# A change to a kernel

A Trainium2 kernel in raw Bass. Each change is traced through the code before it is run; then its result is given, and at the end why.

## The inputs

From the reference program:

~~~python
kernel_name = 'mk_seq_preln_d1_jaxref_r4_6a69b6'
~~~

The reference program's inputs, by name, type and shape:

~~~text
L0_attn_x: float32 [2, 1024, 512]
L0_attn_w_qkv: float32 [512, 1536]
L0_attn_w_out: float32 [512, 512]
L0_attn_decay_param: float32 [16]
L0_ffn_gate_w: float32 [512, 8]
L0_ffn_w_gate: float32 [8, 512, 352]
L0_ffn_w_up: float32 [8, 512, 352]
L0_ffn_w_down: float32 [8, 352, 512]
L0_ffn_sw_gate: float32 [512, 704]
L0_ffn_sw_up: float32 [512, 704]
L0_ffn_sw_down: float32 [704, 512]
~~~

## The kernel

This version passes the check below. Parts that the changes do not touch are left out, as marked.

~~~python
from contextlib import ExitStack
import concourse.bass as bass
from concourse import mybir
P = 128
F32 = mybir.dt.float32
F32R = mybir.dt.float32r
F16 = mybir.dt.float16
BF16 = mybir.dt.bfloat16
I32 = mybir.dt.int32
U32 = mybir.dt.uint32
ALU = mybir.AluOpType
ACT = mybir.ActivationFunctionType
# ... lines 13 to 18 left out
def preln_decay_attention_moe(nc, x, w_qkv, w_out, decay, gate_w, w_gate, w_up, w_down,
                              sw_gate, sw_up, sw_down, out):
    B, S, D = x.shape
    T = B * S
# ... lines 23 to 25 left out
    KC = D // P
    NT = T // P
    BLK = 512
    TPB = BLK // P
    NB = T // BLK
# ... lines 31 to 33 left out
    FC = (F + P - 1) // P
# ... lines 35 to 43 left out
    with ExitStack() as ctx:
        def sb(name, shape, dt=F32, stack=ctx):
            return stack.enter_context(nc.sbuf_tensor(name, shape, dt))
        def psum(name, shape, dt=F32, stack=ctx):
            return stack.enter_context(nc.psum_tensor(name, shape, dt))
# ... lines 49 to 87 left out
        wo_h = asb("wo_h", [P, KC, D], F32R)
        wo_l = asb("wo_l", [P, KC, D], F32R)
# ... lines 90 to 114 left out
        at_l = asb("at_l", [P, 2, KC, BLK], F32R)
        den = asb("den", [P, BLK])
        at_h = asb("at_h", [P, KC, BLK], F32R)
# ... lines 118 to 189 left out
        turn = psum("turn", [P, KC, P], stack=pa)
        RING = 5
        ring = [psum(f"ring{i}", [P, BLK], stack=pa) for i in range(RING)]
        ps_den = psum("ps_den", [P, BLK], stack=pa)
# ... lines 194 to 204 left out
        names = """wk0 wk1 wk2 wk3 wk4 wk5 wk6 wk7 w_in0 w_in1 w_in2 w_hi w_lo consts dec_in dec_e dec_1 dec_ok gw_in
            xl0 xl1 xs0 xs1 stat1 var1 veps1 rstd1 xn1 turned1 hi1 lo1 k_mm v_mm q_mm k_act q_act
            phik_s kv_s sk_s skv_s carry_s phiq_s qk_s num_s den_mm den_max rden_s ex_mm a_s ah_s
            al_s out_mm xr0 xr1 x2_s stat2 var2 veps2 rstd2_s norm2_s hi2_s xn2_s xg0 xg1 gw_sq_s gw_mm gw_set
# ... lines 209 to 214 left out
        blocks = range(NB)
        chunks = range(KC)
# ... lines 217 to 228 left out
        shared_raw = [shared[:, GAP + at:GAP + at + (DN if m // HALVES == 2 else GU)]
                      for m, at in enumerate(shared_at[:-1])] + [last_raw[:, :]]
        shared_done = [shared[:, at:at + raw.shape[1]].bitcast(F16) for at, raw in zip(shared_at, shared_raw)]
        assert shared_at[-1] + GAP == HALVES * EXPERT
        pieces = [(E, m // HALVES, m % HALVES, raw, done) for m, (raw, done) in enumerate(zip(shared_raw, shared_done))]
        SHARED_PIECES = len(pieces)
        pieces += [(e, kind, 0, routed_raw[:, e, at:at + n], routed_done[:, e, 2 * at:2 * (at + n)])
                   for e in range(E) for kind, (at, n) in enumerate(((GATE_AT, GU), (UP_AT, GU), (DOWN_AT, DN)))]
# ... lines 237 to 261 left out
        def turned_x(t):
            return ps_den[:, :].rearrange("p (k q) -> p k q", k=KC) if t < TPB and t % 2 else turn[:, :, :]
        NORM_STEP = 1
        SPLIT_STEP = 9
        assert NT * 2 * E <= 512 and NORM_STEP + SHARED_PIECES < 2 * KC < SPLIT_STEP <= NB * KC - SHARED_PIECES
# ... lines 267 to 270 left out
        release = []
        def bank(eng, freed_by, value):
            m = len(release)
            if m >= RING:
                eng.wait_ge(*release[m - RING])
            release.append((s[freed_by], value))
            return ring[m % RING]
# ... lines 278 to 293 left out
        def _(pe):
            def split_product(ps, pairs):
                steps = []
                for (ah, al), (bh, bl) in pairs:
                    steps += [(ah, bh), (ah, bl), (al, bh)]
                for i, (a, b) in enumerate(steps):
                    ins = pe.matmul(ps, a, b, start=(i == 0), stop=(i == len(steps) - 1))
                return ins
            def column_norms(m):
                w = pieces[m][3]
                pe.wait_ge(s["fold_s"], m + 1)
                if m:
                    pe.wait_ge(s["max_s"], m)
                n = w.shape[1] // 4
                for k in range(2):
                    ins = pe.matmul(norms_of(m), ones_h[:, :], squares[:, k * n:(k + 1) * n],
                                    start=(k == 0), stop=(k == 1))
                ins.then_inc(s["norm_mm"], 1)
            turned = []
            def turn_free():
                if turned:
                    pe.wait_ge(*turned[-1])
            def turn_x1(t):
                pe.wait_ge(s["xn1"], t + 1)
                if t >= TPB:
                    turn_free()
                elif t >= 2:
                    pe.wait_ge(s["lo1"], t - 1)
                turned.append((s["lo1"], t + 1))
                for k in chunks:
                    ins = pe.transpose(turned_x(t)[:, k, :], xn[:, k * P:(k + 1) * P], ident[:, :])
                ins.then_inc(s["turned1"], 1)
            def gate_norms():
                pe.wait_ge(s["over_0"], 1)
                pe.wait_ge(s["gw_sq_s"], 1)
                pe.matmul(ps_gate[:, 0:KC * E], ones_h[:, :], gw_sq[:, :], start=True, stop=True).then_inc(s["gw_mm"], 1)
            def project(n, c, z):
                if n == 0 and c == 0:
                    pe.wait_ge(s["w_lo"], KC * {1: 1, 2: 2, 0: 3}[z])
                i = n * KC + c
                name, freed = {0: ("q", "q_act"), 1: ("k", "k_act"), 2: ("v", "kv_s")}[z]
                items[(n, c, name)] = len(release)
                ps = bank(pe, freed, i + 1)
                pairs = []
                for k in chunks:
                    cols = slice(z * D + c * P, z * D + (c + 1) * P)
                    pairs.append(((wq_h[:, k, cols], wq_l[:, k, cols]), (xnT_h[:, n % 2, k, :], xnT_l[:, n % 2, k, :])))
                split_product(ps[:, :], pairs).then_inc(s[name + "_mm"], 1)
            def sum_heads(n, c):
                i = n * KC + c
                if i == 1:
                    pe.wait_ge(s["consts"], 2)
                pe.wait_ge(s["qk_s"], i + 1)
                if n and c == 1:
                    pe.wait_ge(s["den_max"], n)
# ... lines 349 to 360 stand in the diff
                    pe.wait_ge(s["a_s"], (NB - 1) * KC + c + 1)
                return ps
            def expand(n):
                pe.wait_ge(s["rden_s"], n + 1)
                for c in chunks:
                    if n < NB - 1:
                        items[(n, c, "ex")] = len(release)
                        ps = bank(pe, "a_s", n * KC + c + 1)
                    else:
                        ps = last_bank(c, "a_s", 0)
                    rows = slice(DH * c, DH * (c + 1))
# ... lines 372 to 378 stand in the diff
                    items[(n, j, "out")] = len(release)
                    ps = bank(pe, "x2_s", n * TPB + j + 1)
# ... lines 381 to 388 stand in the diff
                    pe.wait_ge(s["max_s"], SHARED_PIECES)
                pe.wait_ge(*tile_sem("xg", t))
                xg = xg_even if t % 2 == 0 else xg_odd
                at = 2 * E * t
                for k in chunks:
                    pe.matmul(ps_gate[:, at:at + 2 * E], xg[:, k, :], gw_hl[:, k, :], start=(k == 0), stop=False)
                for k in chunks:
                    ins = pe.matmul(ps_gate[:, at:at + E], xg[:, KC + k, :], gw_hl[:, k, 0:E], start=False,
                                    stop=(k == KC - 1))
                ins.then_inc(s["gate_mm"], 1)
            x_halves = lambda b: [xT[:, b, h * KC:(h + 1) * KC] for h in range(2)]
            def product(ps, a, w, n, start, stop):
                steps = [(i, j, k) for k in range(n) for i, j in ((0, 0), (0, 1), (1, 0))]
                for q, (i, j, k) in enumerate(steps):
                    ins = pe.matmul(ps, a[i][:, k, :], w(j, k), start=(start and q == 0),
                                    stop=(stop and q == len(steps) - 1))
                return ins
            def gate_product(u, t, tb, w, first=False):
                pe.wait_ge(s[f"xin{tb}"], 8 * (t - tb) + 16)
                if not first:
                    pe.wait_ge(s["silu_s"], u)
                product(ps_g[:, 0:F], x_halves(tb), w, KC, True, True).then_inc(s["g_mm"], 1)
            def up_product(u, tb, w, first=False):
                if not first:
                    pe.wait_ge(s["hid_s"], u)
                product(ps_u[:, 0:F], x_halves(tb), w, KC, True, True).then_inc(s["u_mm"], 1)
            def turn_hidden(u, first=False):
                pe.wait_ge(s["hid_s"], u + 1)
                if not first:
                    pe.wait_ge(s["hidT_s"], u)
                for c, col in enumerate(FCOL):
                    ins = pe.transpose(turn_h[:, c, :], hid[:, col:col + P], ident[:, :])
                ins.then_inc(s["turned_h"], 1)
            def down_product(u, t, w, start, stop, first=False):
                pe.wait_ge(s["hidT_s"], u + 1)
                if start and not first:
                    pe.wait_ge(s["y_s"], t)
                ins = product(ps_y[:, :], [hidT[:, h] for h in range(2)], w, FC, start, stop)
                if stop:
                    ins.then_inc(s["y_mm"], 1)
            halfword = lambda w, j, n, at, m: w[:, j * n + at:j * n + at + m]
            def shared_gu(kind, half):
                def chunk(j, k):
                    at = (k % 2) * HALVES * F + half * F
                    return halfword(shared_done[HALVES * kind + k // 2], j, GU, at, F)
                return chunk
            def shared_unit(half):
                return shared_gu(0, half), shared_gu(1, half)
            def shared_down(half):
                return lambda j, c: halfword(shared_done[HALVES * 2 + half], j, DN, c * D, D)
            def routed_unit(r):
# ... lines 440 to 457 left out
            for n in blocks:
                def before(step, *args):
                    if n:
                        step(n - 1, *args)
                def logits_of(j):
                    if n >= 2:
                        gate((n - 2) * TPB + j)
                def norm_step(i):
                    if 0 <= i - 1 - NORM_STEP < SHARED_PIECES:
                        column_norms(i - 1 - NORM_STEP)
                def next_x(j):
                    if n + 1 < NB:
                        turn_x1((n + 1) * TPB + j)
                pe.wait_ge(s["lo1"], (n + 1) * TPB)
                project(n, 0, K)
                before(sum_heads, KC - 1)
                project(n, 0, V)
                norm_step(n * KC)
                project(n, 0, Q)
                project(n, 1, K)
                if n == 0:
                    gate_norms()
                logits_of(0)
                project(n, 1, V)
                norm_step(n * KC + 1)
                before(expand)
                project(n, 1, Q)
                logits_of(1)
                project(n, 2, K)
                next_x(0)
                project(n, 2, V)
                logits_of(2)
                sum_heads(n, 1)
                norm_step(n * KC + 2)
                next_x(1)
                project(n, 2, Q)
                next_x(2)
                logits_of(3)
                before(output, 0)
                project(n, 3, K)
                next_x(3)
                before(output, 1)
                project(n, 3, V)
                norm_step(n * KC + 3)
                before(output, 2)
                project(n, 3, Q)
                before(output, 3)
            ring_use = lambda b: max(m for m in range(len(release)) if m % RING == b)
            before_last = (NB - 2) * TPB
            last = (NB - 1) * TPB
            sum_heads(NB - 1, KC - 1)
            pe.wait_ge(s["split_s"], SHARED_PIECES)
            pe.wait_ge(*release[ring_use(0)])
            gate_w, up_w = shared_unit(0)
            gate_product(0, 0, 0, gate_w, True)
# ... lines 513 to 532 stand in the diff
                t, half = u // 2, u % 2
                t_next = (u + 1) // 2
                if u + 1 < HALVES * NT:
                    gate_w, up_w = shared_unit(1 - half)
                else:
                    pe.wait_ge(s["split_s"], len(pieces) - 1)
                    pe.wait_ge(s["tables_s"], 1)
                    gate_w, up_w = routed_unit(0)
                gate_product(u + 1, t_next, t_next % 2, gate_w)
                turn_hidden(u)
                up_product(u + 1, t_next % 2, up_w)
                if u == 1:
                    gate(last + 1)
                if u == 2:
                    gate(last + 2)
                    gate(last + 3)
                if norm_unit(u - 1) is not None:
                    column_norms(norm_unit(u - 1))
                if u == RANK_UNIT:
                    rank_tokens()
                for m in table_choices(u - 1):
                    table_product(m, start=m == 0, stop=m == TOPK * NT - 1)
                down_product(u, t, shared_down(half), half == 0, half == 1, t == 0)
            def job_step(r, b, ahead=2):
                u = HALVES * NT + r
                if ahead >= 1:
                    gate_w, up_w = routed_unit(r + 1)
                    gate_product(u + 1, NT + r + 1, 1 - b, gate_w)
                turn_hidden(u)
                if ahead >= 1:
                    up_product(u + 1, 1 - b, up_w)
                e = pe.value_load(job_e[0:1, bass.ds(r, 1)], min_val=0, max_val=E - 1)
                down_product(u, NT + r, lambda j, c: routed_done[:, e, down_at(j, c):down_at(j, c) + D], True, True)
            pe.wait_ge(s["split_s"], len(pieces))
            with pe.Fori(0, (JOBS - 3) // 2) as i:
                job_step(2 * i, 0)
                job_step(2 * i + 1, 1)
            job_step(JOBS - 3, 0)
            job_step(JOBS - 2, 1, ahead=1)
            job_step(JOBS - 1, 0, ahead=0)
        @block.sync
        def _(sp):
            def load_x(t):
                if t >= TPB:
                    sp.wait_ge(s["xn1"], t - 1)
                sp.dma_start(x_rows(t), xf[t * P:(t + 1) * P, :]).then_inc(x_loaded(t)[0], 16)
            def load_res(t):
                if t >= 2:
                    sp.wait_ge(s["x2_s"], t - 1)
                else:
                    sp.wait_ge(s["xn1"], TPB)
                sp.dma_start(x_res[:, t % 2, :], xf[t * P:(t + 1) * P, :]).then_inc(s[f"xr{t % 2}"], 16)
            def store_tile(t):
                sp.wait_ge(s["x2_s"], t + 1)
# ... lines 587 to 637 left out
            for n in range(NB + 2):
                for j in (0, 1):
                    if n and n + 1 < NB:
# ... lines 641 to 645 left out
                if n + 1 < NB:
# ... lines 647 to 649 left out
                if n + 1 < NB:
                    load_x((n + 1) * TPB + 3)
                if n == NB - 1:
                    turn_tile(0)
                    turn_tile(1)
                for j in (0, 1):
                    if 1 <= n <= NB:
                        store_tile((n - 1) * TPB + j)
                        turn_rows((n - 1) * TPB + j)
                if n == NB:
# ... lines 660 to 673 left out
        def _(pool):
            step = [0]
            def const(ins):
                step[0] += 1
                ins.then_inc(s["cst_a"], 1)
# ... lines 679 to 687 left out
            def rstd_of(mv, ve, rs, gate, value, got, done, by=1.0):
                pool.wait_ge(s[gate], value)
# ... lines 690 to 714 left out
            for n in range(NB + 2):
# ... lines 716 to 718 left out
                if n + 1 < NB:
                    for t in range(TPB):
                        rstd_1((n + 1) * TPB + t)
                for t in (0, 1):
                    if 1 <= n <= NB:
# ... lines 724 to 768 left out
            for t in range(NT - AHEAD + 1):
                for u in (2 * t, 2 * t + 1):
                    if norm_unit(u) is not None:
# ... lines 772 to 777 left out
            for r in range(AHEAD):
                gather(r)
                if r == 0:
                    for u in range(2 * (NT - AHEAD + 1), HALVES * NT):
                        if norm_unit(u) is not None:
# ... lines 783 to 790 left out
        def _(act):
# ... lines 792 to 797 left out
            def hi_w(m):
                act.wait_ge(*raw_in(m))
                act.copy(part_of(m, wq_h, wo_h), raw(m)).then_inc(s["w_hi"], 1)
            def phi_parts(n, c, which):
                i = n * KC + c
                item = k_item if which == 0 else q_item
                act.wait_ge(s["k_mm" if which == 0 else "q_mm"], i + 1)
                if i:
                    act.wait_ge(s["phik_s" if which == 0 else "num_s"], i)
                z = ring[item(n, c) % RING]
                act.activation(exp_z[:, which, :], z[:, :], ACT.Exp)
                act.activation(relu_z[:, which, :], z[:, :], ACT.Relu)\
                    .then_inc(s["k_act" if which == 0 else "q_act"], 1)
            def hi_a(n, c):
                i = n * KC + c
                act.wait_ge(s["a_s"], i + 1)
                if n:
                    act.wait_ge(s["out_mm"], n * TPB)
                act.copy(at_h[:, c, :], num[:, n % 2, c, :]).then_inc(s["ah_s"], 1)
            def hi_2(t):
                act.wait_ge(s["norm2_s"], t + 1)
                if t >= 2:
                    act.wait_ge(s[f"xn2_out{t % 2}"], 16 * (t // 2))
                    act.wait_ge(s[f"xg{t % 2}"], 16 * (t // 2))
                act.copy(xn2_hl[:, t % 2, 0:D], xn2[:, :]).then_inc(s["hi2_s"], 1)
            def square(m):
# ... lines 824 to 827 left out
                elif x < E and kind == 0:
                    act.wait_ge(s[f"w{x}"], 16 * 4)
                elif x == 0 and kind == 2:
# ... lines 831 to 855 left out
            def gate_silu(u, by, first=False):
                act.wait_ge(s["g_mm"], u + 1)
                if not first:
                    act.wait_ge(s["hid_s"], u)
                act.activation(silu[:, :], ps_g[:, 0:F], ACT.Silu, scale=by).then_inc(s["silu_s"], 1)
            def upper_hidT(u, first=False):
                act.wait_ge(s["turned_h"], u + 1)
                act.copy(hidT[:, 0], turn_h[:, 0:FC, :]).then_inc(s["hidTh_s"], 1)
            def move_y(t, b, first=False):
                act.wait_ge(s["y_mm"], t + 1)
                if not first:
                    act.wait_ge(s[f"yo{b}"], 8 * (t - b))
                act.activation(y_job[:, b, :], ps_y[:, :], ACT.Copy, scale=y_scale[:, E:E + 1])\
                    .then_inc(s["y_s"], 1)
            def piece_step(i):
                if i < KC:
                    hi_w(QKV_PARTS + i)
                if 0 <= i - NORM_STEP < SHARED_PIECES:
                    square(i - NORM_STEP)
                if 0 <= i - SPLIT_STEP < SHARED_PIECES:
                    upper(i - SPLIT_STEP)
            for n in blocks:
                def rows_before(j, ago):
                    if n >= ago:
                        hi_2((n - ago) * TPB + j)
                phi_parts(n, 0, 0)
                rows_before(1, 2)
                phi_parts(n, 0, 1)
                rows_before(2, 2)
                piece_step(n * KC)
                phi_parts(n, 1, 0)
                rows_before(3, 2)
                if n:
                    for c in chunks:
                        hi_a(n - 1, c)
                phi_parts(n, 1, 1)
                piece_step(n * KC + 1)
                if n == 0:
                    hi_gate()
                phi_parts(n, 2, 0)
                def next_x(j):
                    if n + 1 < NB:
                        hi_x((n + 1) * TPB + j)
                next_x(0)
                next_x(1)
                phi_parts(n, 2, 1)
                next_x(2)
                piece_step(n * KC + 2)
                phi_parts(n, 3, 0)
                next_x(3)
                rows_before(0, 1)
                phi_parts(n, 3, 1)
                piece_step(n * KC + 3)
# ... lines 909 to 923 stand in the diff
            upper_hidT(1)
            hi_2(last + 3)
            move_y(0, 0, first=True)
            for u in range(2, HALVES * NT):
                t, half = u // 2, u % 2
                if u + 1 < HALVES * NT:
                    gate_silu(u + 1, shared_by)
                else:
                    act.wait_ge(s["tables_s"], 2)
                    gate_silu(u + 1, job_silu[:, 0:1])
                upper_hidT(u)
                for e in range(1, E):
                    if u == max(3 * (e - 1), 4):
                        act.wait_ge(s["over_0"], 2)
                        load_expert(act, e)
                for m in split_pieces(u):
                    upper(m)
                if norm_unit(u) is not None:
                    square(norm_unit(u))
                if u == 3:
                    act.wait_ge(s["rt_exp_in"], 1)
                    act.activation(tab_a[:, :, :], tab_a[:, :, :], ACT.Exp).then_inc(s["rt_exp"], 1)
                if half == 1:
                    move_y(t, t % 2, first=t < 2)
            def job_step(r, b, ahead=2):
                u = HALVES * NT + r
                if ahead >= 1:
                    gate_silu(u + 1, job_silu[:, bass.ds(r + 1, 1)])
                upper_hidT(u)
            with act.Fori(0, (JOBS - 3) // 2) as i:
                job_step(2 * i, 0)
                job_step(2 * i + 1, 1)
            job_step(JOBS - 3, 0)
            job_step(JOBS - 2, 1, ahead=1)
            job_step(JOBS - 1, 0, ahead=0)
        @block.vector
        def _(dve):
            loc = [0]
            def link(ins):
                loc[0] += 1
                ins.then_inc(s["d_route"], 1)
                dve.wait_ge(s["d_route"], loc[0])
            def stats_x(t):
                b = t % 2
                dve.wait_ge(*x_loaded(t))
                if t >= 2:
                    dve.wait_ge(s["xn1"], t - 1)
                dve.bn_stats(stats[:, b, :], x_rows(t)).then_inc(s["stat1"], 1)
                dve.wait_ge(s["stat1"], t + 1)
                dve.bn_aggr(mean_var[:, b, :], stats[:, b, :]).then_inc(s["var1"], 1)
            def norm_x(t):
# ... lines 975 to 984 left out
                dve.wait_ge(s["hi1"], t + 1)
                dve.tensor_tensor(xnT_l[at], turned_x(t), xnT_h[at].bitcast(F32), ALU.subtract)\
                    .then_inc(s["lo1"], 1)
            def lo_w(m):
                dve.wait_ge(s["w_hi"], m + 1)
                dve.tensor_tensor(part_of(m, wq_l, wo_l), raw(m), part_of(m, wq_h, wo_h).bitcast(F32), ALU.subtract)\
                    .then_inc(s["w_lo"], 1)
            def states(n, c):
                i = n * KC + c
                dcol = dec[:, c:c + 1].broadcast_to([P, BLK])
                if i:
                    for name in ("kv_s", "sk_s", "skv_s", "qk_s", "num_s"):
                        dve.wait_ge(s[name], i)
                    dve.wait_ge(s["carry_s"], 2 * i)
                dve.wait_ge(s["k_act"], i + 1)
                dve.scalar_tensor_tensor(out=run_k[:, :], in0=exp_z[:, 0, :], scalar=1.0, in1=relu_z[:, 0, :],
                                         op0=ALU.min, op1=ALU.add).then_inc(s["phik_s"], 1)
                dve.wait_ge(s["phik_s"], i + 1)
                dve.wait_ge(s["v_mm"], i + 1)
                dve.tensor_tensor(run_kv[:, :], run_k[:, :], ring[v_item(n, c) % RING][:, :], ALU.mult)\
                    .then_inc(s["kv_s"], 1)
                start = n % BPS == 0
                if not start:
                    dve.wait_ge(s["carry_s"], 2 * (i - KC + 1))
                dve.tensor_tensor_scan(run_k[:, :], dcol, run_k[:, :], 0.0 if start else carry[:, 0, c:c + 1],
                                       ALU.mult, ALU.add).then_inc(s["sk_s"], 1)
                dve.wait_ge(s["kv_s"], i + 1)
                dve.tensor_tensor_scan(run_kv[:, :], dcol, run_kv[:, :], 0.0 if start else carry[:, 1, c:c + 1],
                                       ALU.mult, ALU.add).then_inc(s["skv_s"], 1)
            def query(n, c):
                i = n * KC + c
                dve.wait_ge(s["q_act"], i + 1)
                phi_q = relu_z[:, 1, :]
                dve.scalar_tensor_tensor(out=phi_q, in0=exp_z[:, 1, :], scalar=1.0, in1=phi_q,
                                         op0=ALU.min, op1=ALU.add).then_inc(s["phiq_s"], 1)
                dve.wait_ge(s["sk_s"], i + 1)
                dve.tensor_copy(carry[:, 0, c:c + 1], run_k[:, BLK - 1:BLK]).then_inc(s["carry_s"], 1)
                dve.wait_ge(s["phiq_s"], i + 1)
                if i >= 2:
                    dve.wait_ge(s["den_mm"], i - 1)
                dve.tensor_tensor(qk[:, c % 2, :], phi_q, run_k[:, :], ALU.mult).then_inc(s["qk_s"], 1)
                dve.wait_ge(s["skv_s"], i + 1)
                dve.tensor_copy(carry[:, 1, c:c + 1], run_kv[:, BLK - 1:BLK]).then_inc(s["carry_s"], 1)
                if n >= 2:
                    dve.wait_ge(s["out_mm"], (n - 1) * TPB)
                dve.tensor_tensor(num[:, n % 2, c, :], phi_q, run_kv[:, :], ALU.mult).then_inc(s["num_s"], 1)
            def denominators(n):
                dve.wait_ge(s["den_mm"], (n + 1) * KC)
                if n:
                    dve.wait_ge(s["ex_mm"], n * KC)
                dve.tensor_scalar(den[:, :], ps_den[:, :], DEN_EPS, None, ALU.max).then_inc(s["den_max"], 1)
# ... lines 1036 to 1057 stand in the diff
                if t >= 2:
                    dve.wait_ge(s[f"x2_out{b}"], 16 * (t // 2))
                    dve.wait_ge(s["norm2_s"], t - 1)
# ... lines 1061 to 1066 stand in the diff
                dve.bn_aggr(mean_var2[:, b, :], stats2[:, b, :]).then_inc(s["var2"], 1)
            def norm_2(t):
                b = t % 2
                dve.wait_ge(s["var2"], t + 1)
                dve.wait_ge(s["rstd2_s"], t + 1)
                if t:
                    dve.wait_ge(s["xn2_s"], t)
                dve.tensor_scalar(xn2[:, :], x2[:, b, :], mean_var2[:, b, 0:1], rstd2[:, b:b + 1],
                                  ALU.subtract, ALU.mult).then_inc(s["norm2_s"], 1)
            def lo_2(t):
                dve.wait_ge(s["hi2_s"], t + 1)
                hl = xn2_hl[:, t % 2, :]
                dve.tensor_tensor(hl[:, D:2 * D], xn2[:, :], hl[:, 0:D], ALU.subtract).then_inc(s["xn2_s"], 1)
            def rest_hidT(u):
                dve.wait_ge(s["hidTh_s"], u + 1)
                dve.tensor_tensor(hidT[:, 1], turn_h[:, 0:FC, :], hidT[:, 0], ALU.subtract).then_inc(s["hidT_s"], 1)
            def hidden(u, by, first=False):
                dve.wait_ge(s["silu_s"], u + 1)
                dve.wait_ge(s["u_mm"], u + 1)
                if not first:
                    dve.wait_ge(s["turned_h"], u)
                dve.scalar_tensor_tensor(out=hid[:, :], in0=ps_u[:, 0:F], scalar=by, in1=silu[:, :],
                                         op0=ALU.mult, op1=ALU.mult).then_inc(s["hid_s"], 1)
            setn = [0]
            def set_link(ins):
                setn[0] += 1
                ins.then_inc(s["d_set"], 1)
                dve.wait_ge(s["d_set"], setn[0])
            def fold(m):
                half = pieces[m][3].shape[1] // 2
                dve.wait_ge(s["square_s"], m + 1)
                dve.tensor_tensor(squares[:, 0:half], squares[:, 0:half], squares[:, half:2 * half], ALU.add)\
                    .then_inc(s["fold_s"], 1)
            def column_max(m):
                x, kind, h, w, done = pieces[m]
                to = part_max[:, kind, h:h + 1] if x == E else col_max[:, x, kind:kind + 1]
                dve.wait_ge(s["norm_mm"], m + 1)
                dve.tensor_reduce(to, norms_of(m), AX_X, ALU.max).then_inc(s["max_s"], 1)
            def set_scales(x, n):
                dve.wait_ge(s["max_s"], SHARED_PIECES + 3 * (n - 1))
                big, he, sc, un = col_max[:, x, :], half_exp[:, x, :], scale[:, x, :], unscale[:, x, :]
                bits = lambda ap: ap.bitcast(I32)
                if x == E:
                    set_link(dve.tensor_tensor(big, part_max[:, :, 0], part_max[:, :, 1], ALU.add))
                set_link(dve.tensor_scalar(big, big, 2.0 ** -120, None, ALU.max))
                set_link(dve.tensor_scalar(he, bits(big), 24, None, ALU.arith_shift_right))
                set_link(dve.tensor_scalar(bits(un), he, 50, None, ALU.add))
                set_link(dve.tensor_scalar(bits(un), bits(un), 1 << 23, None, ALU.mult))
                set_link(dve.tensor_scalar(bits(sc), bits(un), -1, (127 + 127) << 23, ALU.mult, ALU.add))
                dve.tensor_scalar(silu_scale[:, x:x + 1], un[:, 0:1], 1.0 / LN_SCALE, None, ALU.mult)
                dve.tensor_scalar(hid_scale[:, x:x + 1], sc[:, 0:1], HID_SCALE / LN_SCALE, None, ALU.mult)
# ... lines 1118 to 1154 left out
            def gate_scale():
                bits = lambda ap: ap.bitcast(I32)
                steps = [0]
                def gw_link(ins):
                    steps[0] += 1
                    ins.then_inc(s["gw_set"], 1)
# ... lines 1161 to 1172 left out
            for n in blocks:
# ... lines 1174 to 1176 left out
                def tile_before(step, j, ago=1):
                    if n >= ago:
                        step((n - ago) * TPB + j)
                def next_x(step, j):
                    if n + 1 < NB:
# ... lines 1182 to 1186 left out
                    if 0 <= m < SHARED_PIECES:
                        column_max(m)
                    if 0 <= m + 1 < SHARED_PIECES:
                        fold(m + 1)
                    if m == SHARED_PIECES - 1:
                        set_scales(E, 1)
                def split_step(i):
                    if 0 <= i - SPLIT_STEP < SHARED_PIECES:
                        split(i - SPLIT_STEP)
                before(denominators)
                states(n, 0)
                tile_before(lo_2, 1, 2)
                tile_before(norm_2, 2, 2)
                tile_before(residual, 3, 2)
                query(n, 0)
                tile_before(lo_2, 2, 2)
                max_step(n * KC)
                next_x(stats_x, 0)
                next_x(stats_x, 1)
                tile_before(norm_2, 3, 2)
                states(n, 1)
                if n == 0:
                    gate_scale()
                next_x(norm_x, 0)
                tile_before(lo_2, 3, 2)
                before(divide)
                split_step(n * KC)
                query(n, 1)
                max_step(n * KC + 1)
                before(lo_a)
                next_x(lo_x, 0)
                next_x(norm_x, 1)
                next_x(stats_x, 2)
                states(n, 2)
                next_x(lo_x, 1)
                next_x(norm_x, 2)
                next_x(stats_x, 3)
                next_x(lo_x, 2)
                next_x(norm_x, 3)
                split_step(n * KC + 1)
                query(n, 2)
                if n == 0:
                    lo_gate()
                max_step(n * KC + 2)
                next_x(lo_x, 3)
                tile_before(residual, 0)
                states(n, 3)
                tile_before(norm_2, 0)
                tile_before(residual, 1)
                split_step(n * KC + 2)
                tile_before(lo_2, 0)
# ... lines 1238 to 1264 stand in the diff
            residual(t + 7)
            lo_2(t + 6)
            norm_2(t + 7)
            rest_hidT(1)
            lo_2(t + 7)
            hidden(2, shared_by)
            wide = lambda ap: ap.unsqueeze(2).broadcast_to([P, NT, E])
            def softmax_in():
                dve.wait_ge(s["gate_mm"], NT)
                both = ps_gate[:, 0:NT * 2 * E].rearrange("p (t e) -> p t e", e=2 * E)
                dve.tensor_scalar(logits[:, :, :], both[:, :, E:2 * E], logit_un[:, 0:1], None, ALU.mult)\
                    .then_inc(s["logit_s"], 1)
                stores_done(dve)
                dve.wait_ge(s["logit_s"], 1)
                link(dve.scalar_tensor_tensor(out=logits[:, :, :], in0=both[:, :, 0:E], scalar=logit_un[:, 0:1],
                                              in1=logits[:, :, :], op0=ALU.mult, op1=ALU.add))
                link(dve.tensor_reduce(row_a[:, :], logits[:, :, :], AX_X, ALU.max))
                dve.tensor_tensor(tab_a[:, :, :], logits[:, :, :], wide(row_a[:, :]), ALU.subtract)\
                    .then_inc(s["rt_exp_in"], 1)
            def softmax_out():
                dve.wait_ge(s["rt_exp"], 1)
                link(dve.tensor_reduce(row_a[:, :], tab_a[:, :, :], AX_X, ALU.add))
                link(dve.reciprocal(row_b[:, :], row_a[:, :]))
                link(dve.tensor_tensor(score[:, :, :], tab_a[:, :, :], wide(row_b[:, :]), ALU.mult))
            def best_two():
                for t in range(NT):
                    ins = dve.max(top[:, t, :], score[:, t, :])
                link(ins)
            def best_experts():
                for t in range(NT):
                    ins = dve.max_index(top_i[:, t, :], top[:, t, :], score[:, t, :])
                link(ins)
            def picks():
                dve.wait_ge(s["cst_b"], 1)
                link(dve.tensor_scalar(choice_w[:, :, :], top[:, :, 0:TOPK].rearrange("p t k -> p k t"), PICK_SCALE,
                                       None, ALU.mult))
                dve.tensor_copy(entry[:, :, 0], token_1[:, :, :].rearrange("p k t -> p (k t)"))
                weights = choice_w[:, :, :].rearrange("p k t -> p (k t)")
                link(dve.tensor_copy(entry[:, :, 1], weights))
                dve.tensor_tensor(entry[:, :, 2], weights, entry[:, :, 1], ALU.subtract)
                link(dve.tensor_copy(top_f[:, :, :], top_i[:, :, 0:TOPK].rearrange("p t k -> p k t")))
                over_t = iota_e[:, :].unsqueeze(1).broadcast_to([P, NT, E])
                for k in range(TOPK):
                    ins = dve.tensor_tensor(pick[:, k], wide(top_f[:, k, :]), over_t, ALU.is_equal)
                link(ins)
                dve.tensor_tensor(picked[:, :, :], pick[:, 0], pick[:, 1], ALU.add).then_inc(s["picked_s"], 1)
            def first_slots():
                dve.wait_ge(s["route_mm"], 2)
                totals = ps_rank[:, P:2 * P].rearrange("p (t e) -> p e t", e=E)
                link(dve.tensor_copy(count[:, :, :], totals))
                flat = lambda ap: ap.rearrange("p e t -> p (e t)")
# ... lines 1316 to 1389 left out
            for u in range(2, HALVES * NT):
                rest_hidT(u)
                if u + 1 < HALVES * NT:
                    hidden(u + 1, shared_by)
                else:
                    hidden(u + 1, job_hid[:, 0:1])
                if 2 * FIRST_TABLE <= u <= 2 * LAST_TABLE and u % 2 == 0:
                    one_hots(u // 2 - FIRST_TABLE)
                if norm_unit(u - 1) is not None:
# ... lines 1399 to 1406 left out
            def job_step(r, b, ahead=2):
                rest_hidT(HALVES * NT + r)
                if ahead >= 1:
                    hidden(HALVES * NT + r + 1, job_hid[:, bass.ds(r + 1, 1)])
# ... lines 1411 to 1419 left out
def kernel(**inputs):
# ... lines 1421 to 1430 left out
    B, S, D = inputs['L0_attn_x'].shape
# ... lines 1432 to 1435 left out
~~~

## The check

Each version is built for the chip and then run in the instruction-level simulator with its race detector on. The run must end, and the outputs must be finite and agree with the reference within bounds. A version can fail by a data race, a semaphore race, a deadlock, NaN or inf, wrong values, a read of memory that it has not written, or a refusal by the build. The simulator fills memory that was never written with NaN and refuses most reads of bytes that still belong to an earlier tile. The race detector takes semaphore waits and drains, with what follows from them, as order. Queue order serves between TensorE's matmuls and transposes, except in the row-tile case below; on another engine it does not order a compute instruction's write after an earlier compute instruction's read, whatever the distance. It also counts as data races, when nothing orders them, two engines on one PSUM bank and 32-partition quadrant, reads included; two matmuls from different row tiles of one tiling mode into one bank and quadrant; and two Pool instructions in which different Q7 cores both read or both write the same 16 partitions, the cores being counted from each operand's start partition. A wait on an engine's compute instruction covers its earlier compute instructions. Most reads of SBUF or PSUM bytes last written under another tensor's name are refused, padding included.

## Change 1, to the kernel above

~~~diff
--- before.py
+++ after.py
@@ -349,12 +349,14 @@
                 for cc in (c - 1, c):
                     pe.matmul(ps_den[DH * cc:DH * (cc + 1), :], head_of[:, :], qk[:, cc % 2, :],
                               start=True, stop=True, tile_position=(0, DH * cc)).then_inc(s["den_mm"], 1)
-            last_banks = [(turn[:, :, :].rearrange("p k q -> p (k q)"), None), (ring[1], 1), (ring[2], 2), (ring[4], 4)]
+            last_banks = [(turn[:, :, :].rearrange("p k q -> p (k q)"), None), (ps_den, None), (ring[2], 2), (ring[4], 4)]
             def last_bank(c, freed_by, value):
                 ps, m = last_banks[c]
                 if freed_by == "a_s":
-                    if m is None:
+                    if c == 0:
                         turn_free()
+                    elif c == 1:
+                        pe.wait_ge(s["den_max"], NB)
                     else:
                         pe.wait_ge(*release[ring_use(m)])
                 else:
@@ -372,7 +374,8 @@
                     pe.matmul(ps[:, :], of_head[rows, c, :], den[rows, :], start=True, stop=True,
                               tile_position=(DH * c, 0)).then_inc(s["ex_mm"], 1)
             def output(n, j):
-                pe.wait_ge(s["al_s"], (n + 1) * KC)
+                if n < NB - 1 or j:
+                    pe.wait_ge(s["al_s"], (n + 1) * KC)
                 if n == 0 and j == 0:
                     pe.wait_ge(s["w_lo"], PARTS)
                 if n < NB - 1:
@@ -381,8 +384,13 @@
                 else:
                     ps = last_bank(j, "x2_s", 0)
                 tok = slice(j * P, (j + 1) * P)
-                split_product(ps[:, :], [((at_h[:, k, tok], at_l[:, n % 2, k, tok]), (wo_h[:, k, :], wo_l[:, k, :]))
-                                         for k in chunks]).then_inc(s["out_mm"], 1)
+                for k in chunks:
+                    if n == NB - 1 and j == 0:
+                        pe.wait_ge(s["al_s"], n * KC + k + 1)
+                    for i, (a, w) in enumerate(((at_h[:, k, tok], wo_h[:, k, :]), (at_h[:, k, tok], wo_l[:, k, :]),
+                                                (at_l[:, n % 2, k, tok], wo_h[:, k, :]))):
+                        ins = pe.matmul(ps[:, :], a, w, start=(k == 0 and i == 0), stop=(k == KC - 1 and i == 2))
+                ins.then_inc(s["out_mm"], 1)
             def gate(t):
                 if t == 0:
                     pe.wait_ge(s["gw_l_s"], 1)
@@ -513,20 +521,20 @@
             pe.wait_ge(*release[ring_use(3)])
             up_product(0, 0, up_w, True)
             gate(before_last)
-            gate(before_last + 1)
             expand(NB - 1)
             gate_w, up_w = shared_unit(1)
             gate_product(1, 0, 0, gate_w)
             up_product(1, 0, up_w)
+            output(NB - 1, 0)
+            gate(before_last + 1)
+            output(NB - 1, 1)
+            output(NB - 1, 2)
             gate(before_last + 2)
-            output(NB - 1, 0)
-            output(NB - 1, 1)
-            gate(before_last + 3)
-            output(NB - 1, 2)
             pe.wait_ge(s["x2_s"], last + 1)
             turn_hidden(0, True)
             output(NB - 1, 3)
-            pe.wait_ge(s["x2_s"], last + 2)
+            gate(before_last + 3)
+            pe.wait_ge(*release[ring_use(1)])
             down_product(0, 0, shared_down(0), True, False, True)
             gate(last)
             for u in range(1, HALVES * NT):
@@ -909,15 +917,15 @@
             shared_by = silu_scale[:, E:E + 1]
             before_last = (NB - 2) * TPB
             last = (NB - 1) * TPB
+            gate_silu(0, shared_by, True)
             hi_2(before_last + 1)
-            gate_silu(0, shared_by, True)
-            hi_2(before_last + 2)
             for c in chunks:
                 hi_a(NB - 1, c)
+            gate_silu(1, shared_by)
+            hi_2(before_last + 2)
             hi_2(before_last + 3)
-            gate_silu(1, shared_by)
+            upper_hidT(0)
             hi_2(last)
-            upper_hidT(0)
             hi_2(last + 1)
             gate_silu(2, shared_by)
             hi_2(last + 2)
@@ -1036,22 +1044,25 @@
                 dve.wait_ge(s["den_max"], n + 1)
                 dve.reciprocal(den[:, :], den[:, :]).then_inc(s["rden_s"], 1)
             def last_bank(c):
-                return (turn[:, :, :].rearrange("p k q -> p (k q)"), ring[1][:, :], ring[2][:, :], ring[4][:, :])[c]
-            def divide(n):
-                for c in chunks:
+                return (turn[:, :, :].rearrange("p k q -> p (k q)"), ps_den[:, :], ring[2][:, :], ring[4][:, :])[c]
+            def divide(n, which=chunks):
+                for c in which:
                     i = n * KC + c
                     dve.wait_ge(s["ex_mm"], i + 1)
                     dve.wait_ge(s["num_s"], i + 1)
                     a = num[:, n % 2, c, :]
                     dve.tensor_tensor(a, a, last_bank(c) if n == NB - 1 else ring[items[(n, c, "ex")] % RING][:, :], ALU.mult).then_inc(s["a_s"], 1)
-            def lo_a(n):
-                for c in chunks:
+            def lo_a(n, which=chunks):
+                for c in which:
                     i = n * KC + c
                     dve.wait_ge(s["ah_s"], i + 1)
                     a = num[:, n % 2, c, :]
                     dve.tensor_tensor(at_l[:, n % 2, c, :], a, at_h[:, c, :].bitcast(F32), ALU.subtract)\
                         .then_inc(s["al_s"], 1)
             def residual(t):
+                sum_2(t)
+                stats_2(t)
+            def sum_2(t):
                 b = t % 2
                 dve.wait_ge(s["out_mm"], t + 1)
                 dve.wait_ge(*tile_sem("xr", t))
@@ -1061,6 +1072,8 @@
                 n, j = t // TPB, t % TPB
                 dve.tensor_tensor(x2[:, b, :], last_bank(j) if n == NB - 1 else ring[items[(n, j, "out")] % RING][:, :], x_res[:, b, :], ALU.add)\
                     .then_inc(s["x2_s"], 1)
+            def stats_2(t):
+                b = t % 2
                 dve.wait_ge(s["x2_s"], t + 1)
                 dve.bn_stats(stats2[:, b, :], x2[:, b, :]).then_inc(s["stat2"], 1)
                 dve.wait_ge(s["stat2"], t + 1)
@@ -1238,27 +1251,36 @@
                 query(n, 3)
                 max_step(n * KC + 3)
                 split_step(n * KC + 3)
-                tile_before(norm_2, 1)
-                tile_before(residual, 2)
+                if n < NB - 1:
+                    tile_before(norm_2, 1)
+                    tile_before(residual, 2)
             t = (NB - 2) * TPB
             shared_by = hid_scale[:, E:E + 1]
+            sum_2(t + 2)
             denominators(NB - 1)
+            norm_2(t + 1)
+            hidden(0, shared_by, True)
+            divide(NB - 1, (0, 1))
+            lo_a(NB - 1, (0,))
+            divide(NB - 1, (2,))
+            lo_a(NB - 1, (1,))
+            divide(NB - 1, (3,))
+            lo_a(NB - 1, (2, 3))
             lo_2(t + 1)
-            hidden(0, shared_by, True)
+            stats_2(t + 2)
+            sum_2(t + 3)
             norm_2(t + 2)
-            residual(t + 3)
-            divide(NB - 1)
+            stats_2(t + 3)
             lo_2(t + 2)
+            residual(t + 4)
             norm_2(t + 3)
-            lo_a(NB - 1)
+            residual(t + 5)
             lo_2(t + 3)
-            residual(t + 4)
             norm_2(t + 4)
-            residual(t + 5)
+            residual(t + 6)
             lo_2(t + 4)
+            hidden(1, shared_by)
             norm_2(t + 5)
-            hidden(1, shared_by)
-            residual(t + 6)
             rest_hidT(0)
             lo_2(t + 5)
             norm_2(t + 6)
~~~

### Trace

1. Hunks in order.
- PE `last_banks`: entry 1 changes from `ring[1]` to `ps_den`. The first-use waits become `turn_free()`, `den_max >= NB`, and ring releases for entries 2 and 3.
- PE `output`: for the last block, j=0, the `al_s` wait moves inside the k loop. The product is written out inline.
- PE tail: the gates move later, the outputs are reordered, and `x2_s >= last + 2` becomes `release[ring_use(1)]`.
- ACT tail: `gate_silu(0)`, `hi_a`, `gate_silu(1)`, `hi_2` and `upper_hidT(0)` are reordered.
- DVE helpers: `last_bank(1)` is `ps_den`; `divide` and `lo_a` take chunk lists; `residual` is split into `sum_2` and `stats_2`.
- DVE loop end and tail: `norm_2(1)` and `residual(2)` leave the loop for n = NB-1, and the tail is reordered.

2. Does expansion chunk 1 overwrite live sums in `ps_den`? The readers of the sums are the `tensor_scalar` instructions that increment `den_max`. The last `denominators` call waits for `den_mm >= NB*KC` and brings `den_max` to NB, and PE waits for NB before writing. Reciprocal works only on SBUF `den`. The head sums use column tiles and the expansion uses a row tile at row 32, but the `den_max` wait separates them, so no two row tiles overlap in that bank.

3. Output 1 then writes `ps_den`. The printed line `pe.wait_ge(s["a_s"], (NB - 1) * KC + c + 1)` with c=1 requires `a_s` to reach the second divide of the block, which is the DVE read of that bank. `sum_2(last+1)` waits for `out_mm >= last+2` before reading. The name `ps_den` is used on both engines, and the shape is [P, 512]. Each DVE instruction has one PSUM input, as the Trainium skill's PSUM page demands.

4. What protects `ring[1]` now? Ring uses total 12·NB + 8·(NB-1) = 20·NB - 8, so the last index is 1 mod 5. That use is `output(NB-2, 3)`, released by `x2_s >= before_last + 4`, which is `sum_2(t+3)` with t = before_last. The last uses backward are: output 3 on 1, Q3 on 0, output 2 on 4, V3 on 3, output 1 on 2. The definition of `ps_y` is left out; the old wait on output 1's read fits `ring[1]`, and the new wait covers that bank's last reader.

5. Does expansion wait for a sum that DVE places later? Chunk 2 needs `x2_s >= t+2`, done by `residual(t+1)` in the loop. Chunk 3 needs `x2_s >= t+3`, from `sum_2(t+2)`, now ahead of `denominators`. Both precede `divide`, so no cycle forms here.

6. `sum_2(t+2)` precedes `norm_2(t+1)`. Its wait is `norm2_s >= t+1`, meaning tile t was normalised in the loop; it overwrites slot 0 of `x2`, which tile t used. `sum_2(t+3)` needs `norm2_s >= t+2`, given by the moved `norm_2(t+1)`. Then `residual(t+4)` needs t+3, given by `norm_2(t+2)`; `residual(t+5)` needs t+4, given by `norm_2(t+3)`; `residual(t+6)` needs t+5, given by `norm_2(t+4)`. Every one precedes its user.

7. Splitting off `stats_2`: it waits for `x2_s >= tile+1`, its own sum. Slots of `stats2` and `mean_var2` were released by the same-parity `norm2_s` wait in `sum_2`. The order t+2, t+3, t+4 is kept, so `stat2` and `var2` counts still name the right tile. `norm_2(t+2)` follows `stats_2(t+2)`.

8. Attention halves: ACT `hi_a(NB-1, c)` waits for `a_s` in chunk order and for `out_mm >= (NB-1)*TPB`, met by PE before the tail. DVE runs divides 0,1, `lo_a` 0, divide 2, `lo_a` 1, divide 3, `lo_a` 2,3. Each `ah_s` it awaits belongs to a divide already issued. Ahead of `hi_a`, ACT needs `g_mm >= 1` and `norm2_s >= t+2`; PE issues `gate_product(0)` before `expand`, and `norm_2(t+1)` precedes `hidden(0)`.

9. Output 0: chunk k waits for `al_s >= (NB-1)*KC + k + 1`, increments arriving in chunk order. `at_h` chunk k is covered because `lo_a` waited for `ah_s`. The start flag is on (0,0) only and the stop flag on the last of 12, so accumulation is unchanged. Output 1 and later wait for the full count.

10. PE between: `gate_product(1)` needs `silu_s >= 1`, `up_product(1)` needs `hid_s >= 1`; `hidden(0)` precedes the divides and needs `u_mm >= 1`, issued before `expand`. `gate(t+1)` sits after output 0 and needs `lo_2(t+1)`, which follows `lo_a(2,3)` and needs only `hi_2(t+1)`, before `hi_a`. No loop.

11. `gate(t+2)` needs `lo_2(t+2)`: ACT reaches `hi_2(t+2)` after `gate_silu(1)`, with `g_mm >= 2` and `hid_s >= 1` met. `residual(t+4)` then gives `x2_s = last+1`, and `turn_hidden(0)` overwrites `turn` after that read. ACT's `hi_2(t+3)` needs `norm_2(t+3)`, after `residual(t+4)`; `upper_hidT(0)` needs `turn_hidden(0)`. `lo_2(t+3)` needs the former; `lo_2(t+4)` needs `hi_2(last)`, after the latter. `hidden(1)` needs `silu_s >= 2` and `turned_h >= 1`, both available. `rest_hidT(0)` follows, freeing `down_product(0)`. Closed through u=1.

12. Could SP deadlock, since `residual(t+4)` now precedes `lo_2(t+3)`? It needs `xr0` and the store of t+2. `load_res(t+4)` waits only for `x2_s >= t+3`, the condition of `store_tile(t+2)`. With store then turn per tile, as printed for j = 0,1, these can be behind `turn_rows(t+1)`, whose `lo_2(t+1)` is already issued. Likewise `residual(t+5)` follows `lo_2(t+2)`, `residual(t+6)` follows `lo_2(t+3)`, `residual(t+7)` follows `lo_2(t+5)`. The placement of `load_res` and of tiles 2 and 3 is left out, so this order is not fully confirmed.

13. Gate loads: `hi_2(last+1)` needs the load for t+3, freed by `gate(t+1)`; `hi_2(last+3)` needs t+5, freed by `gate(t+3)`, before `down_product(0)`. Gate order stays t, t+1, t+2, t+3, last, with no open accumulation group in `ps_gate` crossed.

14. Later users of `ps_den`'s bank are unseen. Routed `column_norms` wait for `fold_s`.

15. Nothing printed fails. The riskiest new access is expansion 1 and output 1 in `ps_den`, closed by `pe.wait_ge(s["den_max"], NB)` and the `a_s` wait. The remaining risk is a deadlock through the unprinted SP order. The forecast is a pass.

Verdict before the run: it passes the check (chance of passing: 77 in 100).

### Result

The version passed the check. It also gave the right result on a Trainium2 chip.

## Why change 1 passed

A near version deadlocked:

~~~text
DeadlockException: Deadlock detected!
simulate(): machine quiescent with 35 timeline(s) still parked — deadlock:
  core 0 I-1225: parked on SemWait { wait: SyncWait { sync_type: semaphore, id: 162, ant_name: Some("xg0"), wait_mode: sem_ge_imm, wait_value: Some(96), wait_reg: None }, receive_overhead_ns: 29 }
  core 0 I-3937: parked on SemWait { wait: SyncWait { sync_type: semaphore, id: 161, ant_name: Some("xn2_s"), wait_mode: sem_ge_imm, wait_value: Some(11), wait_reg: None }, receive_overhead_ns: 0 }
[cut]
~~~

From that version to this one:

~~~diff
--- before.py
+++ after.py
@@ -1271,5 +1271,4 @@
             sum_2(t + 3)
             norm_2(t + 2)
-            hidden(1, shared_by)
             stats_2(t + 3)
             lo_2(t + 2)
@@ -1281,4 +1280,5 @@
             residual(t + 6)
             lo_2(t + 4)
+            hidden(1, shared_by)
             norm_2(t + 5)
             rest_hidT(0)
~~~

The tightest place is `hidden(1, shared_by)` on DVE. It waits for `turned_h` to reach 1, since it overwrites `hid`. On PE, the increment comes from `turn_hidden(0, True)`. That stands behind `output(NB - 1, 2)`, `gate(before_last + 2)` and `pe.wait_ge(s["x2_s"], last + 1)`. Those need `lo_2(t + 2)` and `residual(t + 4)` from DVE. DVE issues its instructions in order, so both must precede `hidden(1)`. Here they do: `hidden(1)` follows `lo_2(t + 4)`.

The near version put `hidden(1)` before `stats_2(t + 3)` and `lo_2(t + 2)`. DVE then waits for the turn, PE for the gate's input, and that input for the `lo_2(t + 2)` queued behind DVE's wait. The message fits: by the 16 per same-parity tile in `hi_2`, `xg0` at 96 is tile 10's load, and `xn2_s` at 11 is tile 10's `lo_2`. I-1225 is likely the PE gate and I-3937 likely the SP turn for that tile, taking tile 10 as `before_last + 2`; the message names neither engine. Even without the gate, the `x2_s` wait would close the same ring through `residual(t + 4)` (not run).

The rule comes from the code: a wait in an in-order queue must not precede work that its increment depends on.

The trace in hindsight. Step 11 decided it: it placed `lo_2(t+2)` and `residual(t+4)` before the turn and found `turned_h >= 1` available to `hidden(1)`. It did not ask what an earlier place for `hidden(1)` would do, and step 15 named another access as riskiest.



Step 12 rested on the left-out SP order, step 13 on unprinted loads, step 4 on the unseen `ps_y` definition and step 14 on unseen later users. The simulator's pass settles these for its check; the correct chip run is separate evidence.

To carry over. When instructions are reordered in an engine's in-order queue, follow each wait of the moved one back through the other engines' queues, and check that no link needs work now placed after it.
